# A change to a kernel

A Trainium2 kernel in raw Bass. Each change is traced through the code before it is run; then its result is given, and at the end why.

## The inputs

From the reference program:

~~~python
kernel_name = 'mk_flamingo_gated_d1_seqx_r4_27bb30'
~~~

The reference program's inputs, by name, type and shape:

~~~text
x: float32 [16, 256, 256]
ctx_1024: float32 [16, 256, 256]
g_xattn: float32 [1]
g_ffn: float32 [1]
L0_xattn_wq: float32 [256, 256]
L0_xattn_wk: float32 [256, 256]
L0_xattn_wv: float32 [256, 256]
L0_xattn_wo: float32 [256, 256]
L0_ffn_wi: float32 [1024, 256]
L0_ffn_bi: float32 [1024]
L0_ffn_wo: float32 [256, 1024]
L0_ffn_bo: float32 [256]
L0_ffn_lora_A: float32 [8, 16, 256]
L0_ffn_lora_B: float32 [8, 1024, 16]
L0_ffn_gate_w: float32 [8, 256]
L0_ffn_gate_b: float32 [8]
~~~

## The kernel

This version passes the check below. Parts that the changes do not touch are left out, as marked.

~~~python
from contextlib import ExitStack
import numpy as np
import concourse.bass as bass
from concourse import mybir
F32 = mybir.dt.float32
F32R = mybir.dt.float32r
BF16 = mybir.dt.bfloat16
I32 = mybir.dt.int32
ALU = mybir.AluOpType
ACT = mybir.ActivationFunctionType
AX = mybir.AxisListType
P = 128
BATCH, SEQ, D = 16, 256, 256
HEADS, HD = 16, 16
FF, EXPERTS, RANK = 1024, 8, 16
EPS = 1e-5
GB = 2
GT = GB * SEQ
GROUPS = BATCH // GB
TT = GT // P
DK = D // P
QUADS = HEADS // 4
HSLOT = 32
CHUNKS = FF // P
NAG = EXPERTS * RANK + EXPERTS
SPLITS = 3
SROWS = SPLITS * HD
HALF = 8
SCALE = 1.0 / float(np.sqrt(HD))
MASKED = -1e30
RSQRT_MAGIC = 0x5F3759DF
def plan(fills):
    count, where = {}, {}
    for name, bank in fills:
        where[name] = (bank, count.get(bank, 0))
        count[bank] = count.get(bank, 0) + 1
    return where, count
HEAD = [("k", 0), ("k", 1), ("xT", 0), ("xT", 1), ("q", 0), ("q", 1)]
VALUES = [("v", 0), ("v", 1)]
SCORES = []
for _b in range(GB):
    SCORES += [("S", _b, _q, _p) for _q in range(QUADS) for _p in range(3)] + [("mT", _b)]
PROBS = []
for _u in range(GB * QUADS + 1):
    if _u < GB * QUADS:
        PROBS += [("ST", _u // QUADS, _u % QUADS, _p) for _p in range(3)]
    if _u > 0:
        _v = _u - 1
        PROBS += [("AV", _v // QUADS, _v % QUADS)]
        if _v % 2:
            PROBS += [("raw", _v // QUADS, (_v % QUADS) // 2)]
    if _u == QUADS + 1:
        PROBS += [("oT", 0), ("oT", 1)]
    if _u == QUADS + 2:
        PROBS += [("nT", 0)]
TAIL = [("oT", 2), ("oT", 3), ("nT", 1)]
FFN = []
for _c in range(CHUNKS + 3):
    if _c < CHUNKS:
        FFN.append(("up1", _c))
    if 0 <= _c - 1 < CHUNKS:
        FFN.append(("up2", _c - 1))
    if 0 <= _c - 2 < CHUNKS:
        FFN.append(("split", _c - 2))
    if 0 <= _c - 3 < CHUNKS:
        FFN.append(("down", _c - 3))
FFN += [("out", 0), ("out", 1)]
MID = [("wo", 0), ("wo", 1), ("ln2",), ("x2T", 0), ("x2T", 1), ("ag", 0), ("ag", 1), ("route",), ("aT", 0), ("aT", 1)]
M_FILLS, M_COUNT = plan([(("wo", 0), 4), (("wo", 1), 5), (("x2T", 0), 6), (("x2T", 1), 7), (("ag", 0), 4),
                         (("ag", 1), 5), (("aT", 0), 6), (("aT", 1), 7)]
                        + [f for c in range(CHUNKS) for f in ((("up1", c), 4 + c % 2), (("up2", c), 4 + c % 2))]
                        + [(("down", 0), 6), (("down", 1), 7)])
def merge(a, b):
    out, i, j = [], 0, 0
    while i < len(a) or j < len(b):
        if j >= len(b) or (i < len(a) and i * len(b) <= j * len(a)):
            out.append(a[i])
            i += 1
        else:
            out.append(b[j])
            j += 1
    return out
def after(steps, at, more):
    n = steps.index(at) + 1
    return steps[:n] + more + steps[n:]
START = HEAD
_middle = merge(SCORES[10:] + PROBS, FFN[:-4])
_middle = after(_middle, ("ST", 0, 0, 2), [("next ln1",)])
_middle = after(_middle, ("ST", 0, 2, 2), [("next cx",)])
_middle = after(_middle, ("up1", CHUNKS - 1), HEAD[2:4])
_middle = after(_middle, ("AV", 1, 0), HEAD[0:2])
_middle = after(_middle, ("AV", 1, 1), HEAD[4:5])
_middle = after(_middle, ("AV", 1, 2), HEAD[5:6])
BOTH = ([("wo", 0), ("wo", 1)] + VALUES + [("ln2",)] + SCORES[:3] + [("x2T", 0), ("x2T", 1)] + SCORES[3:5]
        + [("ag", 0), ("ag", 1)] + SCORES[5:7] + [("route",)] + SCORES[7:10] + [("aT", 0), ("aT", 1)]
        + _middle + TAIL[:2] + FFN[-4:-3] + TAIL[2:] + FFN[-3:])
M_STEPS = MID + FFN
BOTH_LAST = [s for s in BOTH if s not in HEAD and s[0][:4] != "next"]
ATTENTION = [s for s in BOTH if s not in M_STEPS]
ATTENTION_0 = ATTENTION
for _n in range(3):
    ATTENTION_0 = after(ATTENTION_0, ("ST", 0, _n, 2), [("late weight", _n)])
LAST = M_STEPS
NO_FILL = ("raw", "next ln1", "next cx")
PRE_FILLS, PRE_COUNT = plan([(s, n % 3) for n, s in enumerate(START)])
_rot = [s for s in ATTENTION if s[0] not in NO_FILL + ("AV",)]
A_FILLS, A_COUNT = plan([(s, n % 3) for n, s in enumerate(_rot)]
                        + [(("AV", b, pair), 3) for b in range(GB) for pair in range(QUADS // 2)])
LAST_A_FILLS, _ = plan([(s, A_FILLS[s][0]) for s in ATTENTION if s in A_FILLS and s not in HEAD])
M_KINDS = {s[0] for s in MID + FFN}
NEWTON = 3
LN_LINKS = 5 + 4 * NEWTON
ROUTE_LINKS = 17
A_LINKS = LN_LINKS + TT
M_LINKS = LN_LINKS + ROUTE_LINKS
STACK_DMAS = 2 * DK
class Chain:
    def __init__(self, eng, sem, per):
        self.eng, self.sem, self.per, self.n, self.group = eng, sem, per, 0, 0
    def start(self, group):
        self.group, self.n = group, 0
    def link(self, ins):
        self.n += 1
        ins.then_inc(self.sem, 1)
        self.eng.wait_ge(self.sem, self.group * self.per + self.n)
def flamingo_layer(nc, x, ctxT, g_xattn, g_ffn, wqT, wkT, wvT, woT, wiT, bi, w2T, bo, abT, bT, gate_b, out):
    with ExitStack() as ctx:
        def sb(name, shape, dt):
            return ctx.enter_context(nc.sbuf_tensor(name, shape, dt))
        def sem(name):
            return ctx.enter_context(nc.semaphore(name))
        bank = [ctx.enter_context(nc.psum_tensor(f"bank{i}", [P, 512], F32)) for i in range(8)]
        def pair(name, n, cols):
            return sb(name + "_hi", [P, n, cols], F32R), sb(name + "_lo", [P, n, cols], F32R)
        wq, wk, wv = pair("wq", DK, D), pair("wk", DK, D), pair("wv", DK, D)
        wo = pair("wo", DK, D)
        ab_flat = sb("ab_flat", [P, 2 * DK * NAG + D - NAG], F32R)
        ab = [ab_flat[:, i * DK * NAG:(i + 1) * DK * NAG].rearrange("p (n c) -> p n c", n=DK) for i in range(2)]
        wb = pair("wb", 1, FF)
        wi = pair("wi", DK, FF)
        w2 = pair("w2", CHUNKS, D)
        bi_sb = sb("bi_sb", [P, CHUNKS], F32)
# ... lines 143 to 148 left out
        ident_b = sb("ident_b", [P, P], BF16)
        causal = sb("causal", [P, 1, P], BF16)
        xin = sb("xin", [P, TT, D], F32)
        cin = sb("cin", [P, DK, GT], F32)
        c_hi, c_lo = pair("c", DK, GT)
        xn = sb("xn", [P, TT, D], F32)
        xT_hi, xT_lo = pair("xT", DK, GT)
# ... lines 156 to 229 left out
        held = sem("held")
        def fill(step):
            where, count = (M_FILLS, M_COUNT) if step[0] in M_KINDS else (A_FILLS, A_COUNT)
            b, n = where[step]
            return b, n, count[b]
        def fills_until(step, g):
            if g is START:
                return PRE_FILLS[step][1] + 1
            b, n, per = fill(step)
            if isinstance(g, int) and g == GROUPS - 1 and step in LAST_A_FILLS:
                n = LAST_A_FILLS[step][1]
            return g * per + n + 1 + (0 if step[0] in M_KINDS else PRE_COUNT.get(b, 0))
        def bank_of(step, g):
            return PRE_FILLS[step][0] if g is START else fill(step)[0]
        def wait_full(eng, step, g):
            eng.wait_ge(full[bank_of(step, g)], fills_until(step, g))
        def wait_taken(eng, step, g):
            eng.wait_ge(taken[bank_of(step, g)], fills_until(step, g))
        def wait_free(eng, step, g, first):
            n = fills_until(step, g) - 1
            if not first or n > 0:
                eng.wait_ge(taken[bank_of(step, g)], n)
        def wait_earlier(eng, s, g, per, n, first):
            if not first or n > 0:
                eng.wait_ge(s, g * per + n)
        def hold(eng):
            eng.sem_inc(held, 1)
# ... lines 257 to 270 left out
        NW = len(first_weights)
        weights = first_weights + late_weights
        NSMALL = 5
# ... lines 274 to 276 left out
        heads_dram = nc.dram_tensor("heads_dram", (2, DK, HALF, 2, HD, GT), F32, kind="Internal").ap()
        block = ctx.enter_context(nc.Block())
        @block.sync
        def _(sp):
            def load_group(g):
                sp.wait_ge(xn1_ready, g)
                sp.wait_ge(c_lo_ready, g)
                hold(sp)
                sp.dma_start(xin[:], x_rows[g]).then_inc(x_loaded, 16)
                sp.dma_start(cin[:], c_cols[g]).then_inc(c_loaded, 16)
            def spill(kind, m, g):
                wait_taken(sp, (kind, m), g)
                for part in range(2):
                    sp.dma_start(heads_dram[int(kind == "k"), m, :, part],
                                 compact[:, m, part, :].bitcast(F32)).then_inc((q_spilled, k_spilled)[kind == "k"][m], 16)
            def stack(kind, g, dst, pair_at, single, single_at, s):
                for m in range(DK):
                    sp.wait_ge((q_spilled, k_spilled)[kind == "k"][m], (g + 1) * 32)
                    heads = heads_dram[int(kind == "k"), m].rearrange("h s d t -> (s d) h t")
                    for at_, part in ((pair_at, heads), (single_at, heads[HD * single:HD * (single + 1)])):
                        rows = 64 * m + at_
                        sp.dma_start(dst[rows:rows + part.shape[0], :, :].bitcast(F32), part).then_inc(s, 16)
            def stack_heads(g):
                stack("k", g, k_stack, 0, 0, 2 * HD, k_stacked)
                stack("q", g, q_stack, HD, 0, 0, q_stacked)
            def stack_max(g, b):
                wait_taken(sp, ("mT", b), g)
                for qt in range(2):
                    for m in range(DK):
                        row, head = 64 * m + SROWS, qt * HEADS + m * HALF
                        sp.dma_start(q_stack[row:row + 1, :, b * SEQ + qt * P:b * SEQ + (qt + 1) * P].bitcast(F32),
                                     max_row[head:head + HALF, b, :].bitcast(F32)).then_inc(max_stacked[b], 16)
            def store(f):
                for p in range(2):
                    sp.wait_ge(out_ready, f * 2 + p + 1)
                    hold(sp)
                    sp.dma_start(out_rows[f][:, 2 * p:2 * p + 2, :], fin[:, 2 * p:2 * p + 2, :]).then_inc(out_stored, 16)
            def load_residual(g, has_next):
                wait_full(sp, ("xT", 1), g) if has_next else wait_full(sp, ("x2T", 1), g - 1)
                hold(sp)
                sp.dma_start(xn[:], x_rows[g]).then_inc(res_loaded, 16)
            def group(g, first=False, load_next=True, has_next=True):
                for b in range(GB):
                    stack_max(g, b)
                if load_next:
                    load_group(g + 2)
                load_residual(g, has_next)
                if has_next:
                    for kind, m in (("k", 0), ("k", 1), ("q", 0), ("q", 1)):
                        spill(kind, m, g)
                    wait_full(sp, ("ST", GB - 1, QUADS - 1, 2), g)
                    hold(sp)
                    stack_heads(g + 1)
                if not first:
                    store(g - 1)
            def load_weight(n):
                src, _, stage = weights[n]
                sp.dma_start(stage, src).then_inc(w_loaded[n], 16)
            load_weight(0)
            sp.dma_start(cin[:], c_cols[0]).then_inc(c_loaded, 16)
            sp.dma_start(xin[:], x_rows[0]).then_inc(x_loaded, 16)
            for n in range(1, NW):
                load_weight(n)
            sp.dma_start(gates[:, 0:1], g_xattn.rearrange("(a b) -> a b", a=1).partition_broadcast(P)).then_inc(small_loaded, 16)
            sp.dma_start(gates[:, 1:2], g_ffn.rearrange("(a b) -> a b", a=1).partition_broadcast(P)).then_inc(small_loaded, 16)
            sp.dma_start(bi_sb[:], bi).then_inc(small_loaded, 16)
            sp.dma_start(bo2[:], bo.rearrange("(a b) -> a b", a=1).partition_broadcast(P)).then_inc(small_loaded, 16)
            sp.dma_start(gb_sb[:], gate_b.rearrange("(a b) -> a b", a=1).partition_broadcast(P)).then_inc(small_loaded, 16)
            sp.wait_ge(consts, 3)
            for kind, m in (("k", 0), ("k", 1), ("q", 0), ("q", 1)):
                spill(kind, m, START)
            stack_heads(0)
            load_group(1)
            for n in range(NW, len(weights)):
                load_weight(n)
            group(0, first=True)
            with sp.Fori(1, GROUPS - 2) as g:
                group(g)
            group(GROUPS - 2, load_next=False)
            group(GROUPS - 1, load_next=False, has_next=False)
            store(GROUPS - 1)
            sp.wait_ge(out_stored, 32 * GROUPS)
        @block.tensor
        def _(pe):
            def mm(*a, **k):
                return nc.tensor.matmul(*a, **k)
            def products(dst, lhs, rhs, tiles, more=False):
                todo = [(i, a, b) for i in range(tiles) for a, b in ((0, 0), (0, 1), (1, 0))]
                for n, (i, a, b) in enumerate(todo):
                    last = mm(dst, lhs[a](i), rhs[b](i), start=(n == 0 and not more), stop=(n == len(todo) - 1),
                              skip_group_check=more)
                return last
            def cols(pair_, lo, n):
                return [lambda i, t=t: t[:, i, lo:lo + n] for t in pair_]
            def step(s, g, f, first, first_f):
                kind = s[0]
                if kind in ("next cx", "next ln1", "ln2", "route", "split", "raw", "out"):
                    return
                if kind not in ("AV", "down"):
                    wait_free(pe, s, f if kind in M_KINDS else g, first_f if kind in M_KINDS else first)
                    ps = bank[bank_of(s, f if kind in M_KINDS else g)]
                of = 0 if g is START else g + 1
                if kind == "xT":
                    if s[1] == 0:
                        pe.wait_ge(xn1_ready, of + 1)
                    for t in range(TT):
                        last = nc.tensor.transpose(ps[:, t * P:(t + 1) * P], xn[:, t, s[1] * P:(s[1] + 1) * P], ident[:])
                elif kind == "q":
                    if s[1] == 0:
                        wait_taken(pe, ("xT", 0), g)
                        wait_taken(pe, ("xT", 1), g)
                    last = products(ps[:], cols(wq, s[1] * P, P), cols((xT_hi, xT_lo), 0, GT), DK)
                elif kind == "k":
                    if s[1] == 0:
                        pe.wait_ge(c_hi_ready, of + 1)
                        pe.wait_ge(c_lo_ready, of + 1)
                    last = products(ps[:], cols(wk, s[1] * P, P), cols((c_hi, c_lo), 0, GT), DK)
                elif kind == "v":
                    for i in range(2):
                        last = products(ps[:, i * D:(i + 1) * D], cols((c_hi, c_lo), (2 * s[1] + i) * P, P), cols(wv, 0, D), DK)
                elif kind == "S":
                    _, b, quad, part = s
                    if (b, quad, part) == (0, 0, 0):
                        pe.wait_ge(q_stacked, (g + 1) * 16 * STACK_DMAS)
                        pe.wait_ge(k_stacked, (g + 1) * 16 * STACK_DMAS)
                    rows = slice(64 * (quad // 2), 64 * (quad // 2) + SROWS)
                    heads = range(4) if part == 0 else range(2 * part - 2, 2 * part)
                    width = P if part == 0 else SEQ
                    q0 = b * SEQ + (0 if part == 0 else P)
                    for n, j in enumerate(heads):
                        h = 4 * (quad % 2) + j
                        mm(ps[:, n * width:(n + 1) * width], q_stack[rows, h, q0:q0 + P],
                           k_stack[rows, h, b * SEQ:b * SEQ + width], start=(n == 0), stop=False, skip_group_check=True)
                    edge = ps[:].rearrange("p (n w) -> p n w", w=width)[:, :, width - P:width]
                    last = mm(edge, ident_b[:], causal[:].to_broadcast([P, len(heads), P]), start=False, stop=True, skip_group_check=True)
                elif kind == "mT":
                    wait_taken(pe, ("S", s[1], QUADS - 1, 2), g)
                    last = nc.tensor.transpose(ps[0:2 * HEADS, 0:P], neg_max[:, s[1]].rearrange("p a h -> p (a h)"), ident[:])
                elif kind == "ST":
                    _, b, quad, part = s
                    if (quad, part) == (0, 0):
# ... lines 418 to 426 left out
                elif kind == "AV":
# ... lines 428 to 431 left out
                    if quad % 2 == 0:
                        wait_free(pe, ("AV", b, quad // 2), g, first)
                    c0 = (quad % 2) * SEQ
                    for kt in range(2):
                        for j in range(4):
                            src = probs[:, u % 2, j // 2, (j % 2) * SEQ:(j % 2 + 1) * SEQ] if kt == 0 else \
                                probs[:, u % 2, 2, j * P:(j + 1) * P]
                            last = mm(ps[HSLOT * j:HSLOT * (j + 1), c0 + kt * P:c0 + SEQ],
                                      v_ones[:, 2 * b + kt, 4 * quad + j, :], src,
                                      start=(kt == 0), stop=(kt == 1), skip_group_check=True)
                    last.then_inc(full[3] if quad % 2 else av_done, 1)
                    return
                elif kind == "oT":
                    t = s[1]
                    wait_taken(pe, ("AV", t // 2, 1), g)
                    for quad in range(QUADS):
                        last = nc.tensor.transpose(ps[:, quad * P:(quad + 1) * P], raw[:, quad, t * P:(t + 1) * P], ident[:])
                elif kind == "nT":
                    b = s[1]
                    wait_taken(pe, ("oT", 2 * b + 1), g)
                    for m in range(DK):
                        for i in range(2):
                            last = nc.tensor.transpose(ps[:, m * SEQ + i * P:m * SEQ + (i + 1) * P],
                                                       att[:, 2 * b + i, m * HALF:(m + 1) * HALF, :].rearrange("p h d -> p (h d)"), ident[:])
                elif kind == "wo":
                    if s[1] == 0:
                        wait_taken(pe, ("nT", 0), f)
                        wait_taken(pe, ("nT", 1), f)
                    for i in range(2):
                        last = products(ps[:, i * D:(i + 1) * D], cols((att_hi, att_lo), (2 * s[1] + i) * P, P),
                                        cols(wo, 0, D), DK)
                elif kind == "x2T":
                    if s[1] == 0:
                        pe.wait_ge(xn2_ready, f + 1)
                    for t in range(TT):
                        last = nc.tensor.transpose(ps[:, t * P:(t + 1) * P], xn[:, t, s[1] * P:(s[1] + 1) * P], ident[:])
                elif kind == "ag":
                    if s[1] == 0:
                        wait_taken(pe, ("x2T", 0), f)
                        wait_taken(pe, ("x2T", 1), f)
                    for i in range(2):
                        last = products(ps[:, i * D:(i + 1) * D], cols((xT_hi, xT_lo), (2 * s[1] + i) * P, P),
                                        [lambda j, part=part: ab_flat[:, (part * DK + j) * NAG:(part * DK + j) * NAG + D] for part in range(2)], DK)
                elif kind == "aT":
                    if s[1] == 0:
                        pe.wait_ge(routed, f + 1)
                    src = (a_first, a_diff)[s[1]]
                    for t in range(TT):
                        last = nc.tensor.transpose(ps[:, t * P:(t + 1) * P], src[:, t, :], ident[:])
                elif kind == "up1":
                    c = s[1]
                    if c == 0:
                        wait_taken(pe, ("aT", 0), f)
                        wait_taken(pe, ("aT", 1), f)
                    products(ps[:], cols(wi, c * P, P), cols((xT_hi, xT_lo), 0, GT), DK)
                    last = products(ps[:], cols(wb, c * P, P), cols((a1_hi, a1_lo), 0, GT), 1, more=True)
                elif kind == "up2":
                    last = products(ps[:], cols(wb, s[1] * P, P), cols((a2_hi, a2_lo), 0, GT), 1, more=True)
                elif kind == "down":
                    c = s[1]
                    pe.wait_ge(h_ready, f * CHUNKS + c + 1)
                    for t in range(TT):
                        p = t // 2
                        if c == 0 and t % 2 == 0:
                            wait_free(pe, ("down", p), f, first_f)
                        dst = bank[6 + p][:, (t % 2) * D:(t % 2 + 1) * D]
                        for n, (a, b) in enumerate(((h_hi, 0), (h_hi, 1), (h_lo, 0))):
                            last = mm(dst, a[:, c % 2, t * P:(t + 1) * P], w2[b][:, c, :],
                                      start=(c == 0 and t % 2 == 0 and n == 0), stop=(c == CHUNKS - 1 and n == 2),
                                      skip_group_check=True)
                        if c == CHUNKS - 1 and t % 2:
                            last.then_inc(full[6 + p], 1)
                    if c < CHUNKS - 1:
                        last.then_inc(down_done, 1)
                    return
                last.then_inc(full[bank_of(s, f if kind in M_KINDS else g)], 1)
            def steps(todo, g, first=False, first_f=False):
                for s in todo:
                    step(s, g, None if g is START else g - 1, first, first_f)
            pe.wait_ge(consts, 1)
            pe.wait_ge(w_lo, 1)
            steps(START[:4], START, first=True)
            pe.wait_ge(w_lo, 2)
            steps(START[4:], START, first=True)
            pe.wait_ge(w_lo, NW)
            pe.wait_ge(consts, 4)
            steps(ATTENTION, 0, first=True)
            pe.wait_ge(w_lo, len(weights))
            steps(BOTH, 1, first_f=True)
            with pe.Fori(2, GROUPS - 1) as g:
                steps(BOTH, g)
# ... lines 523 to 525 left out
        def _(act):
            def copy(dst, src):
                return nc.scalar.activation(dst, src, ACT.Copy)
            def split_weight(n):
                _, dst, stage = weights[n]
                act.wait_ge(w_loaded[n], 16)
                copy(dst[0][:], stage).then_inc(w_hi, 1)
            def split_context(g):
                act.wait_ge(c_loaded, 16 * (g + 1))
                copy(c_hi[:], cin[:]).then_inc(c_hi_ready, 1)
            def step(s, g, f, first, first_f):
                kind = s[0]
                if kind == "next cx":
# ... lines 539 to 541 left out
                elif kind == "xT":
                    wait_full(act, s, g)
                    copy(xT_hi[:, s[1], :], bank[bank_of(s, g)][:]).then_inc(hi_h, 1)
                elif kind in ("q", "k"):
                    wait_full(act, s, g)
# ... lines 547 to 549 left out
                    elif g is not START:
                        act.wait_ge(q_spilled[s[1]], of * 32)
                    copy(compact[:, s[1], 0, :], bank[bank_of(s, g)][:]).then_inc(hi_h, 1)
                elif kind == "v":
                    wait_full(act, s, g)
# ... lines 555 to 558 left out
                elif kind == "mT":
                    wait_full(act, s, g)
                    b = fill(s)[0]
                    copy(max_row[:, s[1], :], bank[b][0:2 * HEADS, 0:P]).then_inc(taken[b], 1)
                elif kind == "ST":
                    _, bt, quad, part = s
# ... lines 565 to 567 left out
                    if part == 0:
                        wait_earlier(act, full[3] if quad % 2 else av_done, g, GB * QUADS // 2, u // 2, first)
                    nc.scalar.activation(probs[:, u % 2, part, :], bank[b][:], ACT.Exp, scale=SCALE).then_inc(taken[b], 1)
                elif kind == "raw":
                    _, b, pair_ = s
                    wait_full(act, ("AV", b, pair_), g)
                    copy(raw[:, 2 * pair_:2 * pair_ + 2, b * SEQ:(b + 1) * SEQ],
                         bank[3][:].rearrange("p (q t) -> p q t", q=2)).then_inc(taken[3], 1)
                elif kind == "nT":
                    b = s[1]
                    wait_full(act, s, g)
                    copy(att_hi[:, :, b * SEQ:(b + 1) * SEQ],
                         bank[fill(s)[0]][:].rearrange("p (m t) -> p m t", m=DK)).then_inc(hi_n, 1)
                elif kind == "x2T":
                    wait_full(act, s, f)
                    copy(xT_hi[:, s[1], :], bank[fill(s)[0]][:]).then_inc(hi_m, 1)
                elif kind == "ag":
                    wait_full(act, s, f)
                    copy(a_all[:, 2 * s[1]:2 * s[1] + 2, :],
                         bank[fill(s)[0]][:].rearrange("p (t c) -> p t c", t=2)[:, :, 0:P]).then_inc(hi_m, 1)
                elif kind == "route":
                    act.wait_ge(logits_shifted, f + 1)
                    nc.scalar.activation(pr[:], lg[:], ACT.Exp).then_inc(exp_ready, 1)
                elif kind == "aT":
                    wait_full(act, s, f)
                    copy((a1_hi, a2_hi)[s[1]][:, 0, :], bank[fill(s)[0]][:]).then_inc(hi_m, 1)
                elif kind == "up1":
                    c = s[1]
                    b = fill(s)[0]
                    wait_full(act, s, f)
                    wait_earlier(act, sum_ready, f, CHUNKS, c - 1, first_f)
                    nc.scalar.activation(relu1[:, c % 2, :], bank[b][:], ACT.Relu, bias=bi_sb[:, c:c + 1]).then_inc(taken[b], 1)
                elif kind == "up2":
                    c = s[1]
                    b = fill(s)[0]
                    wait_full(act, s, f)
                    wait_earlier(act, sum_ready, f, CHUNKS, c, first_f)
                    nc.scalar.activation(relu2, bank[b][:], ACT.Relu, bias=bi_sb[:, c:c + 1]).then_inc(taken[b], 1)
                elif kind == "split":
                    c = s[1]
# ... lines 608 to 610 left out
                    copy(h_hi[:, c % 2, :], relu_sum[:, c % 2, :]).then_inc(h_hi_ready, 1)
            def steps(todo, g, first=False, first_f=False):
                for s in todo:
                    step(s, g, None if g is START else g - 1, first, first_f)
            split_weight(0)
            split_context(0)
            split_weight(1)
            steps(START, START, first=True)
            for n in range(2, NW):
                split_weight(n)
            act.wait_ge(small_loaded, 16 * NSMALL)
            nc.scalar.activation(tanh_g[:], gates[:], ACT.Tanh).then_inc(tanh_ready, 1)
            steps(ATTENTION_0, 0, first=True)
            steps(BOTH, 1, first_f=True)
            with act.Fori(2, GROUPS - 1) as g:
                steps(BOTH, g)
            steps(BOTH_LAST, GROUPS - 1)
            steps(LAST, GROUPS)
        @block.vector
        def _(dve):
            v = nc.vector
            chain_a = Chain(dve, dve_a, A_LINKS)
            chain_m = Chain(dve, dve_m, M_LINKS)
            def split_weight(n):
                _, dst, stage = weights[n]
                dve.wait_ge(w_hi, n + 1)
                v.tensor_tensor(dst[1][:], stage, dst[0][:], ALU.subtract).then_inc(w_lo, 1)
            def layernorm(src, chain, ready):
                for t in range(TT):
                    last = v.bn_stats(stats[:, t, :], src[:, t, :])
                chain.link(last)
                hold(dve)
                for t in range(TT):
                    last = v.bn_aggr(moments[:, t, :], stats[:, t, :])
                chain.link(last)
                ve, y, w = nt[:, 0, :], nt[:, 1, :], nt[:, 2, :]
                chain.link(v.tensor_scalar(ve, moments[:, :, 1], EPS, None, ALU.add))
                chain.link(v.tensor_scalar(y.bitcast(I32), ve.bitcast(I32), 1, None, ALU.logical_shift_right))
                chain.link(v.tensor_scalar(y.bitcast(I32), y.bitcast(I32), -1.0, float(RSQRT_MAGIC), ALU.mult, ALU.add))
                for _ in range(NEWTON):
                    chain.link(v.tensor_tensor(w, y, y, ALU.mult))
                    chain.link(v.tensor_tensor(w, w, ve, ALU.mult))
                    chain.link(v.tensor_scalar(w, w, -0.5, 1.5, ALU.mult, ALU.add))
                    chain.link(v.tensor_tensor(y, y, w, ALU.mult))
                for t in range(TT):
                    last = v.tensor_scalar(xn[:, t, :], src[:, t, :], moments[:, t, 0:1], nt[:, 1, t:t + 1], ALU.subtract, ALU.mult)
                last.then_inc(ready, 1)
            def lo_part(s, g, hi_sem, hi_count, dst, hi):
                b = fill(s)[0]
                dve.wait_ge(hi_sem, hi_count)
                v.tensor_tensor(dst, bank[b][:], hi, ALU.subtract).then_inc(taken[b], 1)
            def wide(t2):
                return t2.unsqueeze(2).to_broadcast([P, TT, EXPERTS])
            def route():
                link = chain_m.link
                mx, sm, rs, m1, k1, m2, k2 = (tk[:, i, :] for i in range(7))
                link(v.tensor_reduce(mx, lg[:], AX.X, ALU.max))
                v.tensor_tensor(lg[:], lg[:], wide(mx), ALU.subtract).then_inc(logits_shifted, 1)
                dve.wait_ge(exp_ready, chain_m.group + 1)
                link(v.tensor_reduce(sm, pr[:], AX.X, ALU.add))
                link(v.reciprocal(rs, sm))
                link(v.tensor_tensor(pr[:], pr[:], wide(rs), ALU.mult))
                link(v.tensor_reduce(m1, pr[:], AX.X, ALU.max))
                for m, k, one, p in ((m1, k1, one1, pr), (m2, k2, one2, pr2)):
                    if p is pr2:
                        link(v.scalar_tensor_tensor(out=pr2[:].rearrange("p t e -> p (t e)"), in0=one1[:].rearrange("p t e -> p (t e)"),
                                                    scalar=-2.0, in1=pr[:].rearrange("p t e -> p (t e)"), op0=ALU.mult, op1=ALU.add))
                        link(v.tensor_reduce(m2, pr2[:], AX.X, ALU.max))
                    link(v.tensor_tensor(key[:], p[:], wide(m), ALU.is_ge))
                    link(v.tensor_tensor(key[:], key[:], rank_sb[:].unsqueeze(1).to_broadcast([P, TT, EXPERTS]), ALU.mult))
                    link(v.tensor_reduce(k, key[:], AX.X, ALU.max))
                    link(v.tensor_tensor(one[:], key[:], wide(k), ALU.is_equal))
                link(v.tensor_tensor(gate_val[:], m1, m2, ALU.add))
                v.tensor_scalar(gate_val[:], gate_val[:], tanh_g[:, 1:2], None, ALU.mult)
                link(v.tensor_tensor(one2[:], one2[:], one1[:], ALU.subtract))
                for one, dst in ((one1, a_first), (one2, a_diff)):
                    last = v.tensor_tensor(dst.rearrange("p t (e r) -> p (t e) r", e=EXPERTS),
                                           a_all.rearrange("p t (e r) -> p (t e) r", e=EXPERTS),
                                           one[:].rearrange("p t e -> p (t e)").unsqueeze(2).to_broadcast([P, TT * EXPERTS, RANK]), ALU.mult)
                last.then_inc(routed, 1)
            HI_M = 6
            def step(s, g, f, first, first_f):
                kind = s[0]
                if kind == "late weight":
# ... lines 695 to 698 left out
                elif s in HEAD:
                    of = 0 if g is START else g + 1
                    order = HEAD if g is START else [x for x in BOTH if x in HEAD]
                    b = bank_of(s, g)
                    dve.wait_ge(hi_h, of * len(HEAD) + order.index(s) + 1)
                    if kind == "xT":
                        dst, hi = xT_lo[:, s[1], :], xT_hi[:, s[1], :]
                    else:
                        dst, hi = compact[:, s[1], 1, :], compact[:, s[1], 0, :]
                    v.tensor_tensor(dst, bank[b][:], hi, ALU.subtract).then_inc(taken[b], 1)
                elif kind == "S":
                    _, bt, quad, part = s
# ... lines 711 to 717 left out
                elif kind == "oT":
# ... lines 719 to 723 left out
                    v.tensor_tensor(att[:, t], heads[:, :, 0:HD], inv_sum[:, t].unsqueeze(2).to_broadcast([P, HEADS, HD]),
                                    ALU.mult).then_inc(taken[b], 1)
                elif kind == "nT":
                    b = fill(s)[0]
# ... lines 728 to 731 left out
                elif kind == "wo":
# ... lines 733 to 741 left out
                    v.scalar_tensor_tensor(out=x1[:, 2 * s[1]:2 * s[1] + 2, :].rearrange("p t d -> p (t d)"), in0=bank[b][:],
                                           scalar=tanh_g[:, 0:1], in1=xn[:, 2 * s[1]:2 * s[1] + 2, :].rearrange("p t d -> p (t d)"),
                                           op0=ALU.mult, op1=ALU.add).then_inc(taken[b], 1)
                elif kind == "ln2":
                    wait_taken(dve, ("wo", 0), f)
                    wait_taken(dve, ("wo", 1), f)
                    layernorm(x1, chain_m, xn2_ready)
                elif kind == "x2T":
                    lo_part(s, f, hi_m, f * HI_M + s[1] + 1, xT_lo[:, s[1], :], xT_hi[:, s[1], :])
                elif kind == "ag":
                    b = fill(s)[0]
                    dve.wait_ge(hi_m, f * HI_M + 2 + s[1] + 1)
                    v.tensor_tensor(lg[:, 2 * s[1]:2 * s[1] + 2, :], bank[b][:].rearrange("p (t c) -> p t c", t=2)[:, :, P:NAG],
                                    gb_sb[:].unsqueeze(1).to_broadcast([P, 2, EXPERTS]), ALU.add).then_inc(taken[b], 1)
                elif kind == "route":
                    wait_taken(dve, ("ag", 0), f)
                    wait_taken(dve, ("ag", 1), f)
                    route()
                elif kind == "aT":
                    lo_part(s, f, hi_m, f * HI_M + 4 + s[1] + 1, (a1_lo, a2_lo)[s[1]][:, 0, :], (a1_hi, a2_hi)[s[1]][:, 0, :])
                elif kind == "up2":
                    c = s[1]
                    wait_taken(dve, s, f)
                    wait_earlier(dve, h_ready, f, CHUNKS, c - 1, first_f)
                    v.tensor_tensor(relu_sum[:, c % 2, :], relu1[:, c % 2, :], relu2, ALU.add).then_inc(sum_ready, 1)
                elif kind == "out":
                    p = s[1]
# ... lines 769 to 778 left out
                    last.then_inc(out_ready, 1)
            def steps(todo, g, first=False, first_f=False):
                if g is not START:
                    chain_a.start(g)
                    chain_m.start(g - 1)
                for s in todo:
                    step(s, g, None if g is START else g - 1, first, first_f)
                assert chain_a.n in (0, A_LINKS, A_LINKS - LN_LINKS) and chain_m.n in (0, M_LINKS), (chain_a.n, chain_m.n)
# ... lines 787 to 796 left out
            dve.wait_ge(small_loaded, 16 * NSMALL)
            v.tensor_scalar(bo2[:], bo2[:], 2.0, None, ALU.mult).then_inc(dve_setup, 1)
            dve.wait_ge(dve_setup, 1)
            dve.wait_ge(tanh_ready, 1)
            steps(ATTENTION_0, 0, first=True)
            steps(BOTH, 1, first_f=True)
            with dve.Fori(2, GROUPS - 1) as g:
                steps(BOTH, g)
# ... lines 805 to 807 left out
        def _(pool):
            p_ = nc.gpsimd
            def split_context(g):
                pool.wait_ge(c_hi_ready, g + 1)
                p_.tensor_tensor(c_lo[:], cin[:], c_hi[:], ALU.subtract).then_inc(c_lo_ready, 1)
            def step(s, g, f, first, first_f):
                kind = s[0]
                if kind == "next cx":
                    split_context(g + 1)
                elif kind == "ST":
                    _, b, quad, part = s
                    wait_taken(pool, s, g)
                    hold(pool)
                    n, width = (4, P) if part == 2 else (2, SEQ)
                    blk = probs[:, (b * QUADS + quad) % 2, part, :].rearrange("p (n w) -> p n w", n=n)[:, :, 0:P]
                    p_.affine_select(out=blk, in_=blk, pattern=[[0, n], [1, P]], compare_op=ALU.is_ge, fill=0.0,
                                     base=0, channel_multiplier=-1).then_inc(masked, 1)
                elif kind == "split":
                    c = s[1]
                    pool.wait_ge(h_hi_ready, f * CHUNKS + c + 1)
                    p_.tensor_tensor(h_lo[:, c % 2, :], relu_sum[:, c % 2, :], h_hi[:, c % 2, :], ALU.subtract).then_inc(h_ready, 1)
            def steps(todo, g, first=False, first_f=False):
                for s in todo:
                    step(s, g, None if g is START else g - 1, first, first_f)
            p_.memset(ident[:], 0.0)
            p_.memset(causal[:], 0.0).then_inc(pool_step, 1)
            pool.wait_ge(pool_step, 1)
            p_.affine_select(out=ident[:], in_=ident[:], pattern=[[-1, P]], compare_op=ALU.not_equal, fill=1.0,
                             base=0, channel_multiplier=1)
            p_.affine_select(out=causal[:], in_=causal[:], pattern=[[0, 1], [-1, P]], compare_op=ALU.is_ge, fill=MASKED,
                             base=0, channel_multiplier=1).then_inc(pool_step, 1)
            pool.wait_ge(pool_step, 2)
            p_.tensor_copy(ident_b[:], ident[:]).then_inc(consts, 1)
            split_context(0)
            pool.wait_ge(c_lo_ready, 1)
            for n, half in enumerate((32, 96)):
                p_.memset(k_stack[half:half + 32, :, :].bitcast(F32), 1.0).then_inc(consts, 1)
                pool.wait_ge(consts, n + 2)
            p_.memset(v_ones[:], 1.0)
            p_.memset(ab_flat[:, 2 * DK * NAG:].bitcast(F32), 0.0).then_inc(consts, 1)
            steps(ATTENTION, 0, first=True)
            steps(BOTH, 1, first_f=True)
            with pool.Fori(2, GROUPS - 1) as g:
                steps(BOTH, g)
            steps(BOTH_LAST, GROUPS - 1)
            steps(LAST, GROUPS)
def kernel(x, ctx_1024, g_xattn, g_ffn, L0_xattn_wq, L0_xattn_wk, L0_xattn_wv, L0_xattn_wo, L0_ffn_wi, L0_ffn_bi,
           L0_ffn_wo, L0_ffn_bo, L0_ffn_lora_A, L0_ffn_lora_B, L0_ffn_gate_w, L0_ffn_gate_b):
    import concourse.bacc as bacc
    from concourse.bass_utils import run_bass_kernel_spmd
    def lay(a):
        return np.ascontiguousarray(a)
    x = np.asarray(x)
    arrays = {
# ... lines 862 to 878 left out
    args = [nc.dram_tensor(f"in_{n}", a.shape, mybir.dt.from_np(a.dtype), kind="ExternalInput").ap() for n, a in arrays.items()]
    out = nc.dram_tensor("out", (BATCH * SEQ, D), F32, kind="ExternalOutput").ap()
# ... lines 881 to 884 left out
~~~

## The check

Each version is built for the chip and then run in the instruction-level simulator with its race detector on. The run must end, and the outputs must be finite and agree with the reference within bounds. A version can fail by a data race, a semaphore race, a deadlock, NaN or inf, wrong values, a read of memory that it has not written, or a refusal by the build. The simulator fills memory that was never written with NaN and refuses most reads of bytes that still belong to an earlier tile. The race detector takes semaphore waits and drains, with what follows from them, as order. Queue order serves between TensorE's matmuls and transposes, except in the row-tile case below; on another engine it does not order a compute instruction's write after an earlier compute instruction's read, whatever the distance. It also counts as data races, when nothing orders them, two engines on one PSUM bank and 32-partition quadrant, reads included; two matmuls from different row tiles of one tiling mode into one bank and quadrant; and two Pool instructions in which different Q7 cores both read or both write the same 16 partitions, the cores being counted from each operand's start partition. A wait on an engine's compute instruction covers its earlier compute instructions. Most reads of SBUF or PSUM bytes last written under another tensor's name are refused, padding included.

## Change 1, to the kernel above

~~~diff
--- before.py
+++ after.py
@@ -65,7 +65,8 @@
     if 0 <= _c - 3 < CHUNKS:
         FFN.append(("down", _c - 3))
 FFN += [("out", 0), ("out", 1)]
-MID = [("wo", 0), ("wo", 1), ("ln2",), ("x2T", 0), ("x2T", 1), ("ag", 0), ("ag", 1), ("route",), ("aT", 0), ("aT", 1)]
+EARLY_UPS = (0, 1)
+MID = [("wo", 0), ("wo", 1), ("ln2",), ("x2T", 0), ("x2T", 1), ("ag", 0), ("ag", 1), ("route",), ("wi", 0), ("wi", 1), ("aT", 0), ("aT", 1)]
 M_FILLS, M_COUNT = plan([(("wo", 0), 4), (("wo", 1), 5), (("x2T", 0), 6), (("x2T", 1), 7), (("ag", 0), 4),
                          (("ag", 1), 5), (("aT", 0), 6), (("aT", 1), 7)]
                         + [f for c in range(CHUNKS) for f in ((("up1", c), 4 + c % 2), (("up2", c), 4 + c % 2))]
@@ -88,12 +89,12 @@
 _middle = after(_middle, ("ST", 0, 0, 2), [("next ln1",)])
 _middle = after(_middle, ("ST", 0, 2, 2), [("next cx",)])
 _middle = after(_middle, ("up1", CHUNKS - 1), HEAD[2:4])
-_middle = after(_middle, ("AV", 1, 0), HEAD[0:2])
-_middle = after(_middle, ("AV", 1, 1), HEAD[4:5])
-_middle = after(_middle, ("AV", 1, 2), HEAD[5:6])
+_middle = after(_middle, ("ST", 1, 0, 2), HEAD[0:2])
+_middle = after(_middle, ("AV", 1, 0), HEAD[4:5])
+_middle = after(_middle, ("AV", 1, 1), HEAD[5:6])
 BOTH = ([("wo", 0), ("wo", 1)] + VALUES + [("ln2",)] + SCORES[:3] + [("x2T", 0), ("x2T", 1)] + SCORES[3:5]
-        + [("ag", 0), ("ag", 1)] + SCORES[5:7] + [("route",)] + SCORES[7:10] + [("aT", 0), ("aT", 1)]
-        + _middle + TAIL[:2] + FFN[-4:-3] + TAIL[2:] + FFN[-3:])
+        + [("ag", 0), ("ag", 1), ("route",)] + SCORES[5:8] + [("wi", 0), ("wi", 1)] + SCORES[8:10]
+        + [("aT", 0), ("aT", 1)] + _middle + TAIL[:2] + FFN[-4:-3] + TAIL[2:] + FFN[-3:])
 M_STEPS = MID + FFN
 BOTH_LAST = [s for s in BOTH if s not in HEAD and s[0][:4] != "next"]
 ATTENTION = [s for s in BOTH if s not in M_STEPS]
@@ -109,7 +110,7 @@
 LAST_A_FILLS, _ = plan([(s, A_FILLS[s][0]) for s in ATTENTION if s in A_FILLS and s not in HEAD])
 M_KINDS = {s[0] for s in MID + FFN}
 NEWTON = 3
-LN_LINKS = 5 + 4 * NEWTON
+LN_LINKS = 5 + 3 * NEWTON
 ROUTE_LINKS = 17
 A_LINKS = LN_LINKS + TT
 M_LINKS = LN_LINKS + ROUTE_LINKS
@@ -372,8 +373,13 @@
                 kind = s[0]
                 if kind in ("next cx", "next ln1", "ln2", "route", "split", "raw", "out"):
                     return
+                if kind == "wi":
+                    wait_free(pe, ("up1", s[1]), f, first_f)
+                    products(bank[fill(("up1", s[1]))[0]][:], cols(wi, s[1] * P, P), cols((xT_hi, xT_lo), 0, GT), DK)
+                    return
                 if kind not in ("AV", "down"):
-                    wait_free(pe, s, f if kind in M_KINDS else g, first_f if kind in M_KINDS else first)
+                    if not (kind == "up1" and s[1] in EARLY_UPS):
+                        wait_free(pe, s, f if kind in M_KINDS else g, first_f if kind in M_KINDS else first)
                     ps = bank[bank_of(s, f if kind in M_KINDS else g)]
                 of = 0 if g is START else g + 1
                 if kind == "xT":
@@ -483,7 +489,8 @@
                     if c == 0:
                         wait_taken(pe, ("aT", 0), f)
                         wait_taken(pe, ("aT", 1), f)
-                    products(ps[:], cols(wi, c * P, P), cols((xT_hi, xT_lo), 0, GT), DK)
+                    if c not in EARLY_UPS:
+                        products(ps[:], cols(wi, c * P, P), cols((xT_hi, xT_lo), 0, GT), DK)
                     last = products(ps[:], cols(wb, c * P, P), cols((a1_hi, a1_lo), 0, GT), 1, more=True)
                 elif kind == "up2":
                     last = products(ps[:], cols(wb, s[1] * P, P), cols((a2_hi, a2_lo), 0, GT), 1, more=True)
@@ -649,9 +656,8 @@
                 chain.link(v.tensor_scalar(y.bitcast(I32), y.bitcast(I32), -1.0, float(RSQRT_MAGIC), ALU.mult, ALU.add))
                 for _ in range(NEWTON):
                     chain.link(v.tensor_tensor(w, y, y, ALU.mult))
-                    chain.link(v.tensor_tensor(w, w, ve, ALU.mult))
-                    chain.link(v.tensor_scalar(w, w, -0.5, 1.5, ALU.mult, ALU.add))
-                    chain.link(v.tensor_tensor(y, y, w, ALU.mult))
+                    chain.link(v.scalar_tensor_tensor(out=w, in0=w, scalar=-0.5, in1=ve, op0=ALU.mult, op1=ALU.mult))
+                    chain.link(v.scalar_tensor_tensor(out=y, in0=w, scalar=1.5, in1=y, op0=ALU.add, op1=ALU.mult))
                 for t in range(TT):
                     last = v.tensor_scalar(xn[:, t, :], src[:, t, :], moments[:, t, 0:1], nt[:, 1, t:t + 1], ALU.subtract, ALU.mult)
                 last.then_inc(ready, 1)
@@ -834,7 +840,7 @@
             pool.wait_ge(pool_step, 1)
             p_.affine_select(out=ident[:], in_=ident[:], pattern=[[-1, P]], compare_op=ALU.not_equal, fill=1.0,
                              base=0, channel_multiplier=1)
-            p_.affine_select(out=causal[:], in_=causal[:], pattern=[[0, 1], [-1, P]], compare_op=ALU.is_ge, fill=MASKED,
+            p_.affine_select(out=causal[:, 0, :], in_=causal[:, 0, :], pattern=[[-1, P]], compare_op=ALU.is_ge, fill=MASKED,
                              base=0, channel_multiplier=1).then_inc(pool_step, 1)
             pool.wait_ge(pool_step, 2)
             p_.tensor_copy(ident_b[:], ident[:]).then_inc(consts, 1)
~~~

### Trace

1. The diff, hunk by hunk.
 - `MID` gains `("wi", 0)`, `("wi", 1)`; `EARLY_UPS = (0, 1)`.
 - `_middle`: next-group steps k0, k1 now follow `("ST", 1, 0, 2)`, q0 follows `("AV", 1, 0)`, q1 follows `("AV", 1, 1)`. `BOTH` moves route and inserts the wi steps. The bank 0-2 rotation follows this order.
 - `LN_LINKS` goes from 5 + 4·3 to 5 + 3·3.
 - TensorE `step`: wi writes banks 4 and 5 early; `wait_free` is dropped for up1 0 and 1.
 - up1 0 and 1 skip their wi products.
 - Newton step: two `scalar_tensor_tensor` instead of three instructions, on `w`, `ve`, `y` in `nt`.
 - `affine_select` on `causal` uses a 2-D view and a one-entry pattern.

2. Step lists and `wi` elsewhere. `SCORES[:3]`, `[3:5]`, `[5:8]`, `[8:10]` cover ten entries once each. `ATTENTION` drops everything in `M_STEPS`, so wi leaves it. `M_KINDS` contains "wi", yet `fill` is called only with `("up1", s[1])`, which is in `M_FILLS`. The printed ACT, VectorE and Pool branches have none for "wi" (partly left out: kernel, step), so nothing printed runs there.

3. Does the early wi write hit a live bank 4? Bank 4 order is wo0 (0), ag0 (1), up1 0 (2). `wait_free` waits for `taken[4] >= f*per + 2`, i.e. ag0 taken. VectorE raises that after `dve.wait_ge(hi_m, ...)`, which follows ACT's `a_all` copy. Both readers are covered; bank 5 runs the same way with ag1.

4. Does the sum survive until up1 0? wi begins with `start=True`, and the wb products run with `more=True`, hence `start=False`. Between them TensorE writes S in banks 0-2 and aT in 6 and 7. The Trainium skill's PSUM page says a first matmul clears bits only over its own 2 KiB bank, so bank 4 keeps its bits. The dropped `wait_free` was made by wi with the same count. `xT_hi`/`xT_lo` hold x2T, since ag 0 waited for both x2T takes.

5. Newton arithmetic. Before: w = y²·ve, then 1.5 − 0.5w, then y·w. Now: w = (y²·−0.5)·ve, y = (w + 1.5)·y. The value is the same up to rounding. Links: 5 + 9 = 14 (two after stats and aggr, three setup, nine Newton), matching `LN_LINKS`. Operands are SBUF fp32 with an immediate, each in place at identical addresses. Legal.

6. `causal[:, 0, :]` with `[[-1, P]]` describes the same 128 elements as the old view with `[0, 1]` prepended. Its partitions and `pool_step` increments stay unchanged.

7. HEAD moves: where does `("AV", 1, 0)` lie against `("up1", 7)`? First list: `SCORES[10:]` has 26 − 10 = 16 entries, indices 0-15. PROBS then:
 - u=0: ST 16-18.
 - u=1: ST 19-21, AV(0,0) 22.
 - u=2: ST 23-25, AV(0,1) 26, raw 27.
 - u=3: ST 28-30, AV(0,2) 31.
 - u=4: ST(1,0) 32-34, AV(0,3) 35, raw 36.
 - u=5: ST(1,1) 37-39, AV(1,0) 40, oT0 41, oT1 42.
 - u=6: ST 43-45, AV(1,1) 46, and so on to index 54.
 
 So len(a) = 16 + 39 = 55. FFN has 34 entries, `FFN[:-4]` 30. Indices: up1 0 at 0; c=1 at 1-2; c=2 at 3-5; c=3 at 6-9; c=4 from 10; c=5 from 14; c=6 from 18; up1 7 at 22.

8. `merge` emits a[i] while `i * 30 <= j * 55`. At j=21 (1155), i=39 gives 1170, so b[21] goes out. At j=22 (1210), i=39 gives 1170: emit a[39]; i=40 gives 1200: emit a[40] = AV(1,0). Then i=41 gives 1230 > 1210: emit b[22] = up1 7. AV(1,0) therefore comes immediately before up1 7.

9. Insertions: `after(_middle, ("up1", CHUNKS - 1), HEAD[2:4])` puts xT0, xT1 behind up1 7. `after(_middle, ("AV", 1, 0), HEAD[4:5])` puts q0 directly behind AV(1,0). The order becomes AV(1,0), q0, up1 7, xT0, xT1, oT0. Filtering out M steps for `ATTENTION` leaves AV(1,0), q0, xT0, xT1. Formerly q0 stood behind AV(1,1), index 46, after the xT pair.

10. Does q0 depend on that pair? On TensorE, q with `s[1] == 0` does `wait_taken(pe, ("xT", 0), g)` and the same for xT 1. For g = 0 the count is xT0's index in its bank + 1 + 2 (`PRE_COUNT`: six fills over three banks). START's fills supply 2, and the fills listed before xT0 supply at most its index. The last increment comes from VectorE's xT subtraction, after `wait_ge(hi_h, ...)`, which follows ACT's `wait_full` on the xT0 fill. That fill is issued by TensorE after q0 in its own program. Can another increment meet the count? Later fills of that bank are also behind q0 on TensorE, so none can.

11. The other engines agree on this order: ACT's q0 `wait_full` and VectorE's `hi_h` order both put q0 before xT, so both wait for TensorE. SP stops at its `spill("q", ...)`, behind `wait_taken`. No engine can release TensorE. k0, k1 behind ST(1,0) need only `c_hi_ready` and `c_lo_ready`, from next cx placed after ST(0,2,2), earlier; these are sound.

12. Weighing. The wi early start, Newton rewrite and `causal` view hold on the printed lines. Group 0 already runs `steps(ATTENTION, 0, first=True)`, where q0 waits for a transpose that TensorE would issue next. This is certain on every schedule and comes before any early wi. The forecast is a deadlock in group 0 at q0 on TensorE.

Verdict before the run: it deadlocks (chance of passing: 2 in 100).

### Result

The version deadlocked.

~~~text
DeadlockException: Deadlock detected!
simulate(): machine quiescent with 17 timeline(s) still parked — deadlock:
  core 0 I-113: parked on SemWait { wait: SyncWait { sync_type: semaphore, id: 102, ant_name: Some("full2"), wait_mode: sem_ge_imm, wait_value: Some(19), wait_reg: None }, receive_overhead_ns: 0 }
  core 0 I-3367: parked on SemWait { wait: SyncWait { sync_type: semaphore, id: 100, ant_name: Some("full0"), wait_mode: sem_ge_imm, wait_value: Some(19), wait_reg: None }, receive_overhead_ns: 4 }
  core 0 I-4321: parked on SemWait { wait: SyncWait { sync_type: semaphore, id: 136, ant_name: Some("hi_h"), wait_mode: sem_ge_imm, wait_value: Some(9), wait_reg: None }, receive_overhead_ns: 7 }
[cut]
~~~

## Trying a fix

Steps 8 to 11 found it. By bank rotation, `full0` at 19 is ACT's q0, `full2` at 19 is SP's xT1 in `load_residual`, and `hi_h` at 9 is VectorE's q0; the cut hides TensorE's line. Moving q0 behind `("ST", 1, 2, 2)` follows xT1 and keeps q1's move.

~~~diff
--- before.py
+++ after.py
@@ -91,5 +91,5 @@
 _middle = after(_middle, ("up1", CHUNKS - 1), HEAD[2:4])
 _middle = after(_middle, ("ST", 1, 0, 2), HEAD[0:2])
-_middle = after(_middle, ("AV", 1, 0), HEAD[4:5])
+_middle = after(_middle, ("ST", 1, 2, 2), HEAD[4:5])
 _middle = after(_middle, ("AV", 1, 1), HEAD[5:6])
 BOTH = ([("wo", 0), ("wo", 1)] + VALUES + [("ln2",)] + SCORES[:3] + [("x2T", 0), ("x2T", 1)] + SCORES[3:5]
~~~

ST(1,2,2) is entry 45, emitted after up1 7 and thus after xT0 and xT1; AV(1,1) is entry 46, so q0 still precedes q1. Every engine then waits only on earlier steps, and bank counts follow the list. SP can spill k0 before ACT needs its buffer. Left-out lines, chiefly the late weights' staging buffers against the earlier k steps, are the remaining risk; the early wi and Newton parts hold as traced. Chance of passing: 88 in 100.

The patched version passed the check.

The run confirms that q0 behind the xT pair ends the deadlock; it was not run on a chip. The patch cures the fault with no added wait, but gives up q0 ahead of xT: q0 gains one entry of the first merged list. "Every engine then waits only on earlier steps" is false: ACT's q0 also waits for TensorE's q0, the same step. The risk named in left-out lines did not show.

## Why change 1 failed

The rule is in the code: a wait must not come, in one engine's program, before work on that engine without which the wait cannot be met. TensorE's q0 waits for takes of xT0 and xT1, whose transposes TensorE itself issues. Before change 1 the list protected this: q0 stood behind AV(1,1), past the pair. A chip would hang too; the Trainium skill's hang page lists unsatisfiable semaphore waits as a cause. Not run there.

The trace in hindsight. The forecast was right. Steps 8 to 10 decided it, and they hold.

Step 11 is false in "SP stops at its `spill("q", ...)`": `load_residual` comes before every spill, and its `wait_full(sp, ("xT", 1), g)` already stops SP. Step 11 is also false in that k0, k1 "need only `c_hi_ready` and `c_lo_ready`": TensorE runs `wait_free` for them first.

Step 2 rested partly on left-out branches of `step`. The patched version keeps the early wi products, the Newton rewrite, the `causal` view and the k0, k1 and q1 placements, so the simulator's check raises nothing against those.

To carry over. When a step is moved in a list that all engines replay, work out the merged order and check that no wait needs, directly or through the waits of other engines, work that stands behind that same wait.
